# A change to a kernel

A Trainium2 kernel in Tile. Each change is traced through the code before it is run; then its result is given, and at the end why.

## The reference

~~~python
import numpy as np
import jax
import jax.numpy as jnp
def _softmax(x, axis=-1):
    return jax.nn.softmax(x, axis=axis)
def _gelu(x):
    return jax.nn.gelu(x, approximate=True)
def _silu(x):
    return jax.nn.silu(x)
def _sigmoid(x):
    return jax.nn.sigmoid(x)
def _layernorm(x, axis=-1, eps=1e-05):
    m = jnp.mean(x, axis=axis, keepdims=True)
    v = jnp.var(x, axis=axis, keepdims=True)
    return (x - m) / jnp.sqrt(v + eps)
def _scatter_add(tgt, idx, src, axis=0):
    return tgt.at[idx].add(src)
def _segment_sum(src, seg, n):
    return jax.ops.segment_sum(src, seg, n)
kernel_name = 'mk_macaron_d1_jaxref_r4_0aabdf'
def setup_inputs(seed: int=0):
    np.random.seed(seed)
    _w = jnp.asarray
    def _L0_attn_setup():
        import jax, jax.numpy as jnp
        import numpy as np
        import math
        D_MODEL = 512
        NUM_HEADS = 16
        HEAD_DIM = D_MODEL // NUM_HEADS
        key = jax.random.key(seed)
        k_x, k_wqkv, k_bqkv, k_wo, k_bo = jax.random.split(key, 5)
        B, S = (2, 512)
        scale = 1.0 / math.sqrt(D_MODEL)
        return {'x': jax.random.normal(k_x, (B, S, D_MODEL), dtype=jnp.float32), 'w_qkv': jax.random.normal(k_wqkv, (3 * D_MODEL, D_MODEL), dtype=jnp.float32) * scale, 'b_qkv': jax.random.normal(k_bqkv, (3 * D_MODEL,), dtype=jnp.float32) * 0.01, 'w_out': jax.random.normal(k_wo, (D_MODEL, D_MODEL), dtype=jnp.float32) * scale, 'b_out': jax.random.normal(k_bo, (D_MODEL,), dtype=jnp.float32) * 0.01}
    _L0_attn_in = _L0_attn_setup()
    def _L0_ffn_setup():
        import jax, jax.numpy as jnp
        import numpy as np
        BLOCK_SIZE = 32
        HIDDEN_SIZE = 512
        MLP_DIM = 4096
        NVFP4_LUT = jnp.array([0.0, 0.5, 1.0, 1.5, 2.0, 3.0, 4.0, 6.0, 0.0, -0.5, -1.0, -1.5, -2.0, -3.0, -4.0, -6.0], dtype=jnp.float32)
        def dequant_nvfp4(W_packed, scales, block=BLOCK_SIZE):
            N = W_packed.shape[0]
            low = W_packed & 15
            high = W_packed >> 4 & 15
            idx = jnp.stack([low, high], axis=-1).reshape(N, -1)
            vals = NVFP4_LUT[idx]
            K = vals.shape[1]
            vals = vals.reshape(N, K // block, block) * scales[:, :, None]
            return vals.reshape(N, K)
        key = jax.random.key(seed)
        ks = jax.random.split(key, 7)
        x = jax.random.normal(ks[0], (4, 32, HIDDEN_SIZE), dtype=jnp.float32)
        gate_W_packed = jax.random.randint(ks[1], (MLP_DIM, HIDDEN_SIZE // 2), 0, 64, dtype=jnp.int32)
        gate_scales = jax.random.uniform(ks[2], (MLP_DIM, HIDDEN_SIZE // BLOCK_SIZE), dtype=jnp.float32) * 0.1 + 0.001
        up_W_packed = jax.random.randint(ks[3], (MLP_DIM, HIDDEN_SIZE // 2), 0, 64, dtype=jnp.int32)
        up_scales = jax.random.uniform(ks[4], (MLP_DIM, HIDDEN_SIZE // BLOCK_SIZE), dtype=jnp.float32) * 0.1 + 0.001
        down_W_packed = jax.random.randint(ks[5], (HIDDEN_SIZE, MLP_DIM // 2), 0, 64, dtype=jnp.int32)
        down_scales = jax.random.uniform(ks[6], (HIDDEN_SIZE, MLP_DIM // BLOCK_SIZE), dtype=jnp.float32) * 0.1 + 0.001
        return {'x': x, 'gate_W_packed': gate_W_packed, 'gate_scales': gate_scales, 'up_W_packed': up_W_packed, 'up_scales': up_scales, 'down_W_packed': down_W_packed, 'down_scales': down_scales}
    _L0_ffn_in = _L0_ffn_setup()
    _d = {'L0_attn_x': _L0_attn_in['x'], 'L0_attn_w_qkv': _L0_attn_in['w_qkv'], 'L0_attn_b_qkv': _L0_attn_in['b_qkv'], 'L0_attn_w_out': _L0_attn_in['w_out'], 'L0_attn_b_out': _L0_attn_in['b_out'], 'L0_ffn_gate_W_packed': _L0_ffn_in['gate_W_packed'], 'L0_ffn_gate_scales': _L0_ffn_in['gate_scales'], 'L0_ffn_up_W_packed': _L0_ffn_in['up_W_packed'], 'L0_ffn_up_scales': _L0_ffn_in['up_scales'], 'L0_ffn_down_W_packed': _L0_ffn_in['down_W_packed'], 'L0_ffn_down_scales': _L0_ffn_in['down_scales']}
    _x0 = _d['L0_attn_x']
    _d['L0_attn_x'] = jax.random.normal(jax.random.fold_in(jax.random.key(seed), 1), (1, 2048, 512), dtype=_x0.dtype)
    del _x0
    return _d
def reference(L0_attn_x, L0_attn_w_qkv, L0_attn_b_qkv, L0_attn_w_out, L0_attn_b_out, L0_ffn_gate_W_packed, L0_ffn_gate_scales, L0_ffn_up_W_packed, L0_ffn_up_scales, L0_ffn_down_W_packed, L0_ffn_down_scales):
    def _L0_attn_ref(x, w_qkv, b_qkv, w_out, b_out):
        import jax, jax.numpy as jnp
        import numpy as np
        import math
        D_MODEL = 512
        NUM_HEADS = 16
        HEAD_DIM = D_MODEL // NUM_HEADS
        B, S, D = x.shape
        H, Hd = (NUM_HEADS, HEAD_DIM)
        qkv = jnp.einsum('bsd,ed->bse', x, w_qkv) + b_qkv
        qkv = qkv.reshape(B, S, 3, H, Hd)
        q = jnp.transpose(qkv[:, :, 0], (0, 2, 1, 3))
        k = jnp.transpose(qkv[:, :, 1], (0, 2, 1, 3))
        v = jnp.transpose(qkv[:, :, 2], (0, 2, 1, 3))
        scores = jnp.einsum('bhqd,bhkd->bhqk', q, k) / math.sqrt(Hd)
        causal = jnp.triu(jnp.full((S, S), -jnp.inf, dtype=scores.dtype), k=1)
        scores = scores + causal[None, None]
        attn = jax.nn.softmax(scores, axis=-1)
        out = jnp.einsum('bhqk,bhkd->bhqd', attn, v)
        out = jnp.transpose(out, (0, 2, 1, 3)).reshape(B, S, D)
        return jnp.einsum('bsd,ed->bse', out, w_out) + b_out
    def _L0_ffn_ref(x, gate_W_packed, gate_scales, up_W_packed, up_scales, down_W_packed, down_scales):
        import jax, jax.numpy as jnp
        import numpy as np
        BLOCK_SIZE = 32
        HIDDEN_SIZE = 512
        MLP_DIM = 4096
        NVFP4_LUT = jnp.array([0.0, 0.5, 1.0, 1.5, 2.0, 3.0, 4.0, 6.0, 0.0, -0.5, -1.0, -1.5, -2.0, -3.0, -4.0, -6.0], dtype=jnp.float32)
        def dequant_nvfp4(W_packed, scales, block=BLOCK_SIZE):
            N = W_packed.shape[0]
            low = W_packed & 15
            high = W_packed >> 4 & 15
            idx = jnp.stack([low, high], axis=-1).reshape(N, -1)
            vals = NVFP4_LUT[idx]
            K = vals.shape[1]
            vals = vals.reshape(N, K // block, block) * scales[:, :, None]
            return vals.reshape(N, K)
        B, S, H = x.shape
        xt = x.reshape(B * S, H)
        Wg = dequant_nvfp4(gate_W_packed, gate_scales)
        Wu = dequant_nvfp4(up_W_packed, up_scales)
        Wd = dequant_nvfp4(down_W_packed, down_scales)
        gate = jnp.einsum('th,nh->tn', xt, Wg)
        up = jnp.einsum('th,nh->tn', xt, Wu)
        gelu = jnp.tanh(0.7978845608028654 * (gate + 0.044715 * gate ** 3)) * gate * 0.5 + gate * 0.5
        inter = gelu * up
        out = jnp.einsum('tn,hn->th', inter, Wd)
        return out.reshape(B, S, H)
    x = L0_attn_x
    x = x + 0.5 * _L0_ffn_ref(_layernorm(x, axis=-1), L0_ffn_gate_W_packed, L0_ffn_gate_scales, L0_ffn_up_W_packed, L0_ffn_up_scales, L0_ffn_down_W_packed, L0_ffn_down_scales)
    x = x + _L0_attn_ref(_layernorm(x, axis=-1), L0_attn_w_qkv, L0_attn_b_qkv, L0_attn_w_out, L0_attn_b_out)
    x = x + 0.5 * _L0_ffn_ref(_layernorm(x, axis=-1), L0_ffn_gate_W_packed, L0_ffn_gate_scales, L0_ffn_up_W_packed, L0_ffn_up_scales, L0_ffn_down_W_packed, L0_ffn_down_scales)
    return x
_drawn_inputs = setup_inputs
def setup_inputs(seed=0):
    import zlib
    import numpy as np
    out = dict(_drawn_inputs(seed))
    spreads = {}
    factors = {'L0_attn_w_qkv': 8.0, 'L0_attn_b_qkv': 8.0, 'L0_attn_w_out': 8.0, 'L0_attn_b_out': 200.0}
    for name, (base, spread) in spreads.items():
        noise = np.random.default_rng([zlib.crc32(name.encode()), seed]).standard_normal(out[name].shape)
        drawn = base * np.exp(spread * noise) if base else spread * noise
        out[name] = jnp.asarray(drawn.astype(out[name].dtype))
    for name, factor in factors.items():
        out[name] = (out[name] * factor).astype(out[name].dtype)
    return out
~~~

## The kernel

This version passes the check below. Parts that the changes do not touch are left out, as marked.

~~~python
import itertools
import math
from contextlib import ExitStack
import concourse.bass as bass
import concourse.tile as tile
from concourse import mybir
from concourse.masks import make_identity
from concourse._compat import with_exitstack
F32 = mybir.dt.float32
F16 = mybir.dt.float16
BF16 = mybir.dt.bfloat16
U32 = mybir.dt.uint32
# ... lines 13 to 15 left out
AX = mybir.AxisListType
P = 128
S = 2048
D = 512
H = 16
# ... lines 21 to 24 left out
NPAIR = H // 2
NQ = H // 4
EPS = 1e-5
STARTS = (0, 4, 12, 24)
MASKED = -1e30
@with_exitstack
def macaron_kernel(ctx: ExitStack, tc: tile.TileContext, x, packed, scales, wqk, bqk, wv, bv, wo, bo, out):
# ... lines 32 to 37 left out
    ps_one = ctx.enter_context(tc.tile_pool(name="ps_one", bufs=7, space=PSUM))
# ... lines 39 to 57 left out
    class Norm:
        def __init__(
            self, phase, tb, t_out, temp, on_act=(0, 1, 2, 3), on_pool=(), moments_on_act=False, power=False
        ):
# ... lines 62 to 66 left out
            if moments_on_act:
                total, square = column("total"), column("square")
                def sums():
                    for i in range(4):
                        nc.scalar.activation(temp(f"sum_{nm}_{i}"), tiles[i], AF.Identity, accum_out=total[:, i : i + 1])
                    nc.scalar.activation(total, total, AF.Identity, scale=-1.0 / D)
                def squares():
                    for i in range(4):
                        nc.scalar.activation(
                            temp(f"sq_{nm}_{i}"), tiles[i], AF.Square, bias=total[:, i : i + 1],
                            accum_out=square[:, i : i + 1],
# ... lines 78 to 105 left out
            def normalize(i):
                xn[i] = temp(f"xn_{nm}_{i}")
                if i in on_act:
                    nc.scalar.activation(xn[i], tiles[i], AF.Identity, bias=nbias[:, i : i + 1], scale=rstd[:, i : i + 1])
                else:
                    eng = nc.gpsimd if i in on_pool else nc.vector
                    eng.tensor_scalar(xn[i], tiles[i], mv[:, i, 0:1], rstd[:, i : i + 1], ALU.subtract, ALU.mult)
            def transpose(i):
                xnv = xn[i].rearrange("t (jc p b) -> t jc b p", jc=2, b=2)
                pt = ps_one.tile([P, 4, P], F32, tag="one", name=f"pt_{nm}_{i}")
                for k in range(4):
                    nc.tensor.transpose(pt[:, k, :], xnv[:, k // 2, k % 2, :], ident)
                nc.scalar.copy(t_out[:, :, i * P : (i + 1) * P], pt)
# ... lines 119 to 123 left out
        def steps(self):
            first, second = self.moments
            def rest():
                second()
                self.scales()
            return [first, rest] + self.tiles()
# ... lines 130 to 135 left out
    def ffn(phase, finish, behind, loads, ready=(), first_w=None):
        with tc.tile_pool(name=f"w{phase}", bufs=1) as wp, tc.tile_pool(name=f"dq{phase}", bufs=1) as dq, tc.tile_pool(
            name=f"act{phase}", bufs=1
        ) as ap:
            def load_codes(m, g, h):
# ... lines 141 to 143 left out
                if m < 2:
                    cols = slice(256 * h, 256 * h + 256)
# ... lines 146 to 179 left out
            class Rows:
                def __init__(self, g, h, w=None):
                    self.flat = weights(f"w_{phase}_{g}_{h}") if w is None else w
# ... lines 183 to 185 left out
                    if phase == 2 and w is None:
# ... lines 187 to 189 left out
                def steps(self, m):
                    w = self.w[:, m]
                    a11, a21, a12, a22, s3, s2, s4 = [w[:, i] for i in range(7)]
                    eng = nc.gpsimd
# ... lines 194 to 196 left out
                    ) + [
                        lambda: eng.tensor_tensor(s3, a11, a21, ALU.subtract),
                        lambda: eng.tensor_tensor(s2, a22, s3, ALU.subtract),
                        lambda: eng.tensor_tensor(a21, a21, a22, ALU.add),
                        lambda: eng.tensor_tensor(s4, a12, s2, ALU.subtract),
# ... lines 202 to 204 left out
                def inner_sums(self):
                    key = self.g, self.h
                    kept_sums[key] = store.tile([P, 4, 7, P], F32, tag=f"kept_sums_{key}", name=f"kept_sums_{key}")
                    steps = []
                    for part in (slice(0, 4), slice(4, 7)):
                        a11, a12, a21, a22 = [self.w[:, m, part, c, :] for m in range(2) for c in range(2)]
                        made = []
                        def make(k, x, y, op, part=part, made=made):
                            t = normed(f"inner_{phase}_{self.g}_{self.h}_{k}_{part.start}")
                            t = t[:, : (part.stop - part.start) * P].rearrange("p (i n) -> p i n", n=P)
                            made.append(t)
                            nc.gpsimd.tensor_tensor(t, x, made[k - 1] if y is None else y, op)
                            nc.sync.dma_start(out=kept_sums[key][:, k, part, :], in_=t)
                        steps += [
# ... lines 219 to 223 left out
                    return steps
# ... lines 225 to 228 left out
            def token_sums(tp):
                eng = nc.vector
                first = nc.gpsimd if phase == 2 and tp == 0 else eng
# ... lines 232 to 235 left out
                return [
                    lambda: first.tensor_tensor(t3, b22, b12, ALU.subtract),
                    lambda: eng.tensor_tensor(t2, t3, b11, ALU.add),
                    lambda: eng.tensor_tensor(b12, b12, b11, ALU.subtract),
                    lambda: eng.tensor_tensor(t4, b21, t2, ALU.subtract),
# ... lines 241 to 247 left out
            def pump(n):
                for _ in range(min(n, len(background))):
                    background.pop(0)()
# ... lines 251 to 255 left out
            def slot(g, rows, tp, sums, fill, rate, groups=()):
# ... lines 257 to 271 left out
                for m, done in ((0, gelu), (1, gated)):
# ... lines 273 to 277 left out
                    for i in ORDER:
                        ps = ps_one.tile([P, 512], F32, tag="one", name=f"{names[m]}{i}_{nm}")
                        product(ps, a[i], b[i])
                        if i == 1:
                            u2 = temp("u2")
                            nc.scalar.copy(u2, ps)
# ... lines 284 to 292 left out
                        elif i == 5:
                            u4 = temp("u4")
                            nc.scalar.copy(u4, ps)
# ... lines 296 to 306 left out
                        if groups:
                            run(groups.pop(0))
                        if sums:
                            sums.pop(0)()
                        if fill:
                            fill.pop(0)()
                return inter
            def down_pieces(g, tp, wd, inter):
# ... lines 315 to 317 left out
                eng, parts = (nc.gpsimd, 2) if phase == 1 else (nc.vector, 1)
                sums = []
                for q in range(parts):
                    cols = bass.ts(q, 512 // parts)
                    a11, a21, a12, a22, d3, d2, d4 = [t[:, :, cols] for t in (i0a, i0b, i1a, i1b, s3, s2, s4)]
                    sums += [
                        lambda o=d3, x=a11, y=a21: eng.tensor_tensor(o, x, y, ALU.subtract),
                        lambda o=a21, x=a21, y=a22: eng.tensor_tensor(o, x, y, ALU.add),
                        lambda o=d2, x=a21, y=a11: eng.tensor_tensor(o, x, y, ALU.subtract),
                        lambda o=d4, x=a12, y=d2: eng.tensor_tensor(o, x, y, ALU.subtract),
# ... lines 328 to 332 left out
                def piece(i, q):
                    nm = f"{phase}_{g}_{tp}_{q}"
                    ps = ps_one.tile([P, 2, 256], F32, tag="one", name=f"po{i}_{nm}")
# ... lines 336 to 343 left out
                    def from_bank(dst, other):
                        stt(dst, ps, 0.5, other, ALU.mult, ALU.add)
                    adder = nc.vector if (g, tp, q) == (NG - 1, 1, 1) else nc.gpsimd
                    def add(dst, other):
                        adder.tensor_tensor(dst, dst, other, ALU.add)
# ... lines 349 to 380 left out
            def down_steps(wd, g):
                steps = []
                for c in range(2):
                    steps += dequant_steps(2, g, c, *load_codes(2, g, c), lambda b, c=c: wd[:, 2 * c : 2 * c + 2, b, :])
                b11, b12, b21, b22, t3, t2, t4 = [wd[:, i] for i in range(7)]
                eng = nc.gpsimd
                return steps + [
                    lambda: eng.tensor_tensor(t3, b22, b12, ALU.subtract),
                    lambda: eng.tensor_tensor(b12, b12, b11, ALU.subtract),
                    lambda: eng.tensor_tensor(t2, b22, b12, ALU.subtract),
                    lambda: eng.tensor_tensor(t4, b21, t2, ALU.subtract),
                ]
            def run(steps):
                for f in steps:
# ... lines 395 to 401 left out
            if phase == 1:
# ... lines 403 to 409 left out
                n1 = Norm(
                    "f1", 1, xT[1], lambda nm: ap.tile([P, D], F32, tag=tags.pop(), name=nm, bufs=2),
                    on_act=(), on_pool=(0, 1),
                )
                gate, up = rows.steps(0), rows.steps(1)
# ... lines 415 to 418 left out
                for m in range(2):
                    second.load(m)
                    background += second.steps(m)
# ... lines 422 to 431 left out
            fill = ([], [])
            for g in range(NG):
                if g == 0:
                    first = [slot(g, rows, 0, *fill, 2, early)]
                    pump(1 << 30)
                else:
                    second = Rows(g, 1)
                    if phase == 1:
                        for m in range(2):
                            second.load(m)
                            background += second.steps(m)
                        rows.keep()
                    first = [slot(g, rows, 0, *fill, 2)]
# ... lines 445 to 453 left out
                first.append(slot(g, rows, 1, [], [], 1))
# ... lines 455 to 457 left out
                fill = down_pieces(g, 0, wd, [first[0], last[0]])
                if g + 1 < NG:
                    rows = Rows(g + 1, 0)
                    if phase == 1:
                        for m in range(2):
                            rows.load(m)
                            background += rows.steps(m)
# ... lines 465 to 469 left out
                last.append(slot(g, second, 1, *fill, 2))
                pump(1 << 30)
                fill = down_pieces(g, 1, wd, [first[1], last[1]])
            run(fill[0])
            groups = behind(normed)
            for piece in fill[1]:
                piece()
                if groups:
                    run(groups.pop(0))
# ... lines 479 to 486 left out
    def fetch(slot, pair):
        for k, (g, h, i) in enumerate(pair):
# ... lines 489 to 493 left out
    def outer_sums(b1, b2, ts, t4, eng):
        b11, b21, b12, b22 = b1[:, 0:2, :], b1[:, 2:4, :], b2[:, 0:2, :], b2[:, 2:4, :]
        s3, s2, s4 = ts[:, 0:2, :], ts[:, 2:4, :], t4[:, 0:2, :]
        return [
            lambda: eng.tensor_tensor(s3, b22, b12, ALU.subtract),
            lambda: nc.vector.tensor_tensor(s2, s3, b11, ALU.add),
            lambda: nc.vector.tensor_tensor(s4, b21, s2, ALU.subtract),
            lambda: eng.tensor_tensor(b12, b12, b11, ALU.subtract),
# ... lines 502 to 509 left out
    def second_ffn(finish, ready, slots):
        with tc.tile_pool(name="w2", bufs=1) as wp, tc.tile_pool(name="act2", bufs=1) as ap:
# ... lines 512 to 524 left out
            class Tokens:
# ... lines 526 to 531 left out
                def sums(self, x):
                    t3, t2, t4 = [self.ys[:, x, k, :] for k in range(3)]
                    if x < 2:
                        part = slice(256 * x, 256 * x + 256)
# ... lines 536 to 560 left out
            def pair(n, tokens, pieces, hooks):
# ... lines 562 to 565 left out
                def bank(k):
                    return ps_one.tile([P, 2, 256], F32, tag="one", name=f"{k}_{nm}")
# ... lines 568 to 574 left out
                for k, (g, h, i) in enumerate(pair_of(n)):
# ... lines 576 to 584 left out
                for y in order:
# ... lines 586 to 589 left out
                    if y == 1:
# ... lines 591 to 593 left out
                        nc.scalar.copy(u1, d)
                    elif y == 5:
# ... lines 596 to 598 left out
                        nc.scalar.copy(u5, f)
# ... lines 600 to 603 left out
                    elif y == 6:
                        product(d, 6)
                        u2 = taken("u2")
                        nc.scalar.copy(u2, d)
# ... lines 608 to 613 left out
                    else:
                        product(d, 4)
                        nc.scalar.copy(o[:, :, 1, :256], d)
# ... lines 617 to 620 left out
            def recombine(n):
                sums, gelus, gated = [], [], []
                half = n // NP
                for g, h, i in pair_of(n):
                    o = {j: outs.get((half, g, h, j)) for j in range(1, 8)}
                    def add(dst, other, eng=nc.vector):
                        sums.append(lambda: eng.tensor_tensor(dst, dst, other, ALU.add))
                    def done(row, second, t, g=g, h=h):
                        gelus.append(lambda: nc.scalar.activation(t[:, 0, :], t[:, 0, :], AF.Gelu_apprx_tanh))
# ... lines 630 to 637 left out
                        gated.append(gate)
# ... lines 639 to 661 left out
            def down(half, g):
# ... lines 663 to 675 left out
                def piece(i, q):
# ... lines 677 to 680 left out
                    if new:
                        pool, tag = (ps_acc, "acc") if key == "d" and (q == 0 or not final) else (ps_one, "one")
# ... lines 683 to 696 left out
                    def add(dst, other):
                        adder.tensor_tensor(dst, dst, other, ALU.add)
# ... lines 699 to 727 left out
            class Later:
# ... lines 729 to 739 left out
                def scales(self):
                    eng = nc.gpsimd
                    eng.tensor_scalar(self.rstd, self.mv[:, :, 1], EPS, None, ALU.add)
                    eng.tensor_tensor(self.rstd, self.rstd, expo, ALU.pow)
                    eng.tensor_scalar(self.nbias, self.mv[:, :, 0], -1.0, None, ALU.mult)
                    eng.tensor_tensor(self.nbias, self.nbias, self.rstd, ALU.mult)
                def normalize(self, i):
                    x_ = self.x[i]
                    nc.scalar.activation(
                        x_, x_, AF.Identity, bias=self.nbias[:, i : i + 1], scale=self.rstd[:, i : i + 1]
                    )
                def transpose(self, i):
                    xnv = self.x[i].rearrange("t (jc p b) -> t jc b p", jc=2, b=2)
                    pt = ps_one.tile([P, 4, P], F32, tag="one", name=f"pt_later_{i}")
                    for k in range(4):
                        nc.tensor.transpose(pt[:, k, :], xnv[:, k // 2, k % 2, :], ident)
                    nc.scalar.copy(self.tiles[i // 4][:, :, (i % 4) * P : (i % 4 + 1) * P], pt)
# ... lines 757 to 760 left out
            def at(half, n, step, *steps):
                hooks.setdefault((half * NP + n, step), []).extend(steps)
            def call(f, *args):
                return lambda: f(*args)
# ... lines 765 to 779 left out
            for i, place in enumerate(where):
# ... lines 781 to 798 left out
            for n in range(2 * NP + 1):
                mine = {k: hooks.pop((n, k), []) for k in range(7)}
# ... lines 801 to 804 left out
                if n == 2 * NP:
                    pieces.pop(0)()
                    for f in mine[1] + mine[4] + mine[6] + down_sums[:2]:
                        f()
                    pieces.pop(0)()
# ... lines 810 to 814 left out
                if n + 4 < 2 * NP:
                    mine[6].append(call(fetch, slot(n + 4), pair_of(n + 4)))
                due = n % 7
                plan = [[], []]
                if pieces:
                    for k, f in enumerate(down_sums):
                        if due == (1, 1, 2, 3)[k]:
                            mine[(2, 5, 2, 2)[k]].append(f)
# ... lines 823 to 827 left out
                if n == NP:
                    pieces.pop(0)()
                if n == NP + 6:
                    for q in range(2):
                        residual[q] = res.tile([P, 4, D], F32, tag=f"xq{q}", name=f"xq_second_{q}")
                        nc.sync.dma_start(out=residual[q].rearrange("p t n -> p (t n)"), in_=away[:, q, :])
                if due == 6:
                    assert not pieces
                    down_sums, pieces = down(n // NP, n % NP // 7)
    def attention(xT, xT_f, wqk_wv, next_w):
        with tc.tile_pool(name="aw", bufs=1) as aw, tc.tile_pool(name="qk", bufs=1) as qkp, tc.tile_pool(
            name="pp", bufs=4
        ) as pp, tc.tile_pool(name="an", bufs=2) as an:
            wqk_sb, wv_sb, bv_sb = qkv_views(wqk_wv)
            wo_bo = weights("wo_bo")
            wo_sb = wo_bo[:, : 4 * D].rearrange("p (u n) -> p u n", u=4)
            bo_sb = wo_bo[:, 4 * D : 5 * D]
            mrow = wo_bo[:, 5 * D :].bitcast(BF16)
            ones_b = aw.tile([P, P], BF16, tag="ones_b", name="ones_b")
# ... lines 847 to 859 stand in the diff
            nc.sync.dma_start(out=bo_sb, in_=bo.partition_broadcast(P))
            qT = [qkp.tile([P, S], F32, tag=f"qT{i}", name=f"qT{i}") for i in range(2)]
            kT = [qkp.tile([P, S], F32, tag=f"kT{i}", name=f"kT{i}") for i in range(2)]
            split = [qkp.tile([P, 4, 64], BF16, tag=f"split{i}", name=f"split{i}") for i in range(2)]
            for t in split:
                nc.gpsimd.memset(t, 0.0)
            dens = [qkp.tile([P, 256], F32, tag=f"den{i}", name=f"den{i}") for i in range(2)]
            vals = qkp.tile([P, NT, NPAIR // 2, 2 * HD], F32, tag="vals", name="vals")
            ones_f = aw.tile([P, HD], F32, tag="ones_f", name="ones_f")
            nc.gpsimd.memset(ones_f, 1.0)
            def normed(nm):
                return an.tile([P, D], F32, tag="both", name=nm)
            norms = []
            for tb in (2, 3):
                xT.append(x_transposed("a", tb))
                norms += Norm("a", tb, xT[tb], normed).steps()
            def project_qk(u):
                w = wqk_sb
                def piece(tb, j):
                    ps = ps_one.tile([P, 512], F32, tag="one", name=f"pqk_{u}_{j}_{tb}")
# ... lines 880 to 887 left out
            def project_v(half):
                def piece(t2):
                    ps = ps_one.tile([P, 2, 256], F32, tag="one", name=f"pv_{half}_{t2}")
# ... lines 891 to 906 left out
            def project_out(u):
                def piece(t):
                    po = ps_one.tile([P, 512], F32, tag="one", name=f"pp_{u}_{t}")
# ... lines 910 to 914 left out
            def quadrant(p, a):
                r = 2 * (p % 2) + a
                return slice(HD * r, HD * r + HD)
            later, divisions = [], {}
            def at(steps, piece):
                divisions.setdefault(now + steps, []).append(piece)
            pending, avs = [], [None]
            def run_later(now):
                while later and later[0][0] <= now:
                    later.pop(0)[1]()
            def around(g, whole, diagonal):
                n = len(whole) if g + 1 < NB else len(whole) // 2
                return whole[:n] + diagonal + whole[n:]
            def maxima(p):
                q, k = qT[(p // 2) % 2], kT[(p // 2) % 2]
                for g in range(NB):
                    parts = an.tile([P, 2, 4, g + 1], F32, tag=f"parts{g}", name=f"parts_{p}_{g}")
                    whole = [(i, kb) for i in range(4) for kb in range(g)]
                    steps = around(g, whole, [(i, g) for i in (3, 2, 1, 0)])
# ... lines 934 to 957 stand in the diff
                            nmax = an.tile([P, 2, 4], F32, tag="nmax", name=f"nmax_{p}_{g}")
                            nc.vector.tensor_reduce(nmax, parts, AX.X, ALU.max, negate=True)
                            sp = split[g % 2]
                            left = nmax
                            for j in range(3):
                                piece = sp.rearrange("p i (a c) -> p a i c", c=HD)[:, :, :, j]
                                nc.gpsimd.tensor_copy(piece, left)
                                if j < 2:
                                    nxt = an.tile([P, 2, 4], F32, tag=f"left{j}", name=f"left{j}_{p}_{g}")
                                    nc.gpsimd.tensor_tensor(nxt, left, piece, ALU.subtract)
                                    left = nxt
                            def rows(g=g, sp=sp):
                                halves = (p % 2,) if p + 1 < NPAIR else (0, 1)
                                h = slice(64 * halves[0], 64 * halves[-1] + 64)
                                row = ps_one.tile([P, 512], BF16, tag="one", name=f"row_{p}_{g}")
                                for b in range(4):
                                    for i in halves:
# ... lines 975 to 981 stand in the diff
                    attnT[p // 2] = an.tile([P, S], F32, tag="attnT", name=f"attnT_{p // 2}", bufs=3)
                dst = attnT[p // 2]
                def order(g):
                    return around(g, list(range(4 * g)), list(range(4 * g, 4 * g + 4)))
                def columns(product, operand, off, **kw):
                    for a in range(2):
                        for h in range(2):
                            group = slice(HD * (2 * a + h), HD * (2 * a + h) + HD)
                            if off <= h * P:
                                dst_ = avs[0][group, product, :].rearrange("p (x n) -> p x n", x=2)
                                rhs = operand[:, a, :].rearrange("p (x y n) -> p x y n", x=2, y=2)[:, :, h, :]
                            elif off <= (2 + h) * P:
                                dst_ = avs[0][group, product, P:]
                                rhs = operand[:, a, (2 + h) * P : (3 + h) * P]
                            else:
                                continue
                            lhsT = ones_f if product else kw["v"][:, HD * a : HD * a + HD]
                            nc.tensor.matmul(
                                dst_, lhsT=lhsT, rhs=rhs, start=kw.get("start", False), stop=True, skip_group_check=True
                            )
                two, summed = [], []
                def denominators():
                    for operand, off in summed.pop(0):
                        columns(1, operand, off)
                def values(g, n, off, pt):
                    c = order(g)[n]
                    if n == 0:
                        avs[0] = ps_acc.tile([P, 2, 256], F32, tag="acc", name=f"av_{p}_{g}")
                    columns(0, pt, off, v=vals[:, c, p % 4, :], start=(n == 0))
                    last = n + 1 == len(order(g))
                    if (n > 0 and n % 2 == 0) or last:
                        denominators()
                    if last:
                        both = an.tile([P, 2, 256], F32, tag="both", name=f"both_{p}_{g}")
                        nc.scalar.copy(both, avs[0])
                        rc = dens[g % 2]
                        direct = p == NPAIR - 1
                        if not direct:
                            flat = store.tile([4, 256], F32, tag=f"flat{g % 2}", name=f"flat_{p}_{g}")
                            packs = an.tile([16, 64], F32, tag="packs", name=f"packs_{p}_{g}")
                            for r in range(4):
                                nc.sync.dma_start(out=flat[r : r + 1, :], in_=both[HD * r : HD * r + 1, 1, :])
                            nc.sync.dma_start(out=packs, in_=flat.rearrange("a (j n) -> (a j) n", j=4))
                        def inverse():
                            nc.vector.reciprocal(packs, packs)
                            back = store.tile([4, 256], F32, tag=f"back{g % 2}", name=f"back_{p}_{g}")
                            nc.sync.dma_start(out=back.rearrange("a (j n) -> (a j) n", j=4), in_=packs)
                            for r in range(4):
                                nc.sync.dma_start(out=rc[HD * r : HD * r + HD, :], in_=back[r].partition_broadcast(HD))
                        def chunk(j):
                            n = slice(j // 2 * P, j // 2 * P + P)
                            if direct and j % 2 == 0:
                                nc.vector.reciprocal(rc[:, n], both[:, 1, n])
                            for a in range(2):
                                r = slice(HD * (2 * a + j % 2), HD * (2 * a + j % 2) + HD)
                                nc.gpsimd.tensor_tensor(
                                    dst[quadrant(p, a), bass.ts(4 * g + j, P)], both[r, 0, n], rc[r, n], ALU.mult
                                )
                        if not direct:
                            at(4, inverse)
                        for j in range(4):
                            at((2 if direct else 8) + j, lambda j=j: chunk(j))
                def step(g, n, copied):
                    c = order(g)[n]
                    off = max(0, c - 4 * g) * P
# ... lines 1047 to 1049 left out
                    def rows_of(a):
                        return slice(HD * a, HD * a + HD) if copied else quadrant(p, a)
                    def maxrows(a):
                        r = rows_of(a)
                        ps[a] = ps_one.tile([P, 512], F32, tag="one", name=f"ps_{p}_{g}_{c}_{a}")
                        nc.tensor.matmul(
                            ps[a][:, off:],
                            lhsT=ones_b[r.start : r.start + 3, :],
                            rhs=mrow[r.start : r.start + 3, g * 512 + off : (g + 1) * 512],
                            start=True, stop=False,
                        )
                    def matmuls(a):
                        r = rows_of(a)
                        nc.tensor.matmul(
                            ps[a][:, off:],
                            lhsT=k[r, bass.ts(c, P)],
                            rhs=q[r, g * 512 + off : (g + 1) * 512],
                            start=False, stop=True,
                        )
# ... lines 1069 to 1090 stand in the diff
                            if g + 1 == NB and n + 1 == len(order(g)):
                                summed.append([(one, off_1), (other, off_2)])
                            else:
                                s = pp.tile([P, 2, 512], F32, tag="sum", name=f"sum_{p}_{g}_{n}", bufs=2)
                                eng = nc.vector if p + 1 == NPAIR or off_2 else nc.gpsimd
                                if off_1 < off_2:
                                    eng.tensor_copy(s[:, :, off_1:off_2], one[:, :, off_1:off_2])
                                for a in range(1 if eng is nc.vector else 2):
                                    heads = slice(0, 2) if eng is nc.vector else a
                                    eng.tensor_tensor(
# ... lines 1101 to 1110 stand in the diff
            now = 0
            def spread(*lists):
                out = [[] for _ in range(NB)]
                for pieces in lists:
                    n = len(pieces) // NB
                    for g in range(NB):
                        out[g] += pieces[n * g : n * g + n]
                return out
            def block_of(n):
                return max(g for g in range(NB) if STARTS[g] <= n)
            def after_step(diagonal, fill):
                nonlocal now
                now += 1
                run_later(now)
                for step in divisions.pop(now, ()):
                    step()
                if diagonal:
                    for _ in range(-(-len(fill[0]) // fill[1])):
                        fill[0].pop(0)()
                    fill[1] -= 1
            qk, v = project_qk(0), project_v(0)
            for piece in qk[:4]:
                piece()
                for step in norms[:3]:
# ... lines 1135 to 1144 stand in the diff
                for step in norms[:2]:
                    step()
                del norms[:2]
                if n >= 4 and (n - STARTS[block_of(n)]) % (block_of(n) + 1) == 0:
                    fill.pop(0)()
            assert not fill
            plan = {
                0: lambda: spread(project_qk(1)),
                2: lambda: spread(project_qk(2)),
                3: lambda: spread(project_out(0)),
                4: lambda: spread(project_v(1)[2:] + [lambda: None] * 2, project_qk(3)),
                5: lambda: spread(project_out(1)),
            }
            refill = {1: 2, 3: 3}
            nc.sync.dma_start(out=wqk_sb, in_=wqk[1])
            for p in range(NPAIR):
                if p in refill:
                    nc.sync.dma_start(out=wqk_sb, in_=wqk[refill[p]])
# ... lines 1163 to 1169 left out
                if p + 1 == NPAIR:
                    o2, o3 = project_out(2), project_out(3)
                    fills = [o2[:4], o2[4:8], o2[8:12] + o3[:4], []]
                    for i in range(4):
                        extra.setdefault(STARTS[3] + 1 + 2 * i, []).append(o3[4 + i])
                    for tb in range(2):
                        xT_f.append(x_transposed("f2", tb))
                        norm = Norm(
                            "f2", tb, xT_f[tb], lambda nm: an.tile([P, D], F32, tag="xn", name=nm), (), power=True
                        )
                        for i, step in enumerate(norm.steps()):
                            after = 2 + i if tb == 0 else (8, 9, 10, 11, 12, 12, 13, 13, 14, 15)[i]
                            extra.setdefault(STARTS[3] + after, []).append(step)
                ahead = maxima(p + 1) if p + 1 < NPAIR else iter(())
                if p + 2 == NPAIR:
                    for t in (qT, kT):
                        nc.sync.dma_start(out=t[0][0:64, :], in_=t[1][64:128, :])
                n = 0
                for steps in attend(p, 2 if p + 1 == NPAIR else 1):
                    if n in STARTS:
                        fill = [fills[STARTS.index(n)], 4]
                    if p == 0 and n < NT:
# ... lines 1192 to 1210 stand in the diff
                        n += 1
            assert not later
            xT_f += [x_transposed("f2_sums", tb) for tb in (2, 3)]
            for step in outer_sums(*xT_f, nc.vector) + inner_first(xT_f[0], xT_f[3]):
                step()
            while pending:
                pending.pop(0)()
            rest = o2[12:] + o3[8:12]
            for piece in rest[:4]:
                piece()
            for when in sorted(divisions):
                for step in divisions[when]:
                    step()
            for piece in rest[4:] + o3[12:]:
                piece()
    xT_a, xT_f, early = [], [], {}
    def norms_behind(temp):
        for tb in range(2):
            xT_a.append(x_transposed("a", tb))
        a, b = [Norm("a", tb, xT_a[tb], temp) for tb in range(2)]
        tiles = staggered(a, b)
        tiles[1].append(b.moments[1])
        tiles[2].append(b.scales)
# ... lines 1234 to 1310 left out
~~~

## The check

Each version is built for the chip and then run in the instruction-level simulator with its race detector on. The run must end, and the outputs must be finite and agree with the reference within bounds. A version can fail by a data race, a semaphore race, a deadlock, NaN or inf, wrong values, a read of memory that it has not written, or a refusal by the build. The simulator fills memory that was never written with NaN and refuses most reads of bytes that still belong to an earlier tile. Tile gives a tile its slot at its first write; tiles of one tag take their slots in the order in which the code first writes them, while other ready work may be reordered; a deadlock over slots is found when the kernel is built.

## Change 1, to the kernel above

~~~diff
--- before.py
+++ after.py
@@ -847,13 +847,12 @@
             nc.gpsimd.memset(ones_b, 1.0)
             identb = aw.tile([P, P], BF16, tag="identb", name="identb")
             make_identity(nc, identb)
-            mask_f = aw.tile([P, P], F32, tag="mask_f", name="mask_f")
+            mask_f = aw.tile([P, 512], F32, tag="mask_f", name="mask_f")
             nc.gpsimd.memset(mask_f, 0.0)
             nc.gpsimd.affine_select(
-                out=mask_f, in_=mask_f, compare_op=ALU.is_ge, fill=MASKED, base=0, pattern=[[-1, P]], channel_multiplier=1
+                out=mask_f[:, 3 * P :], in_=mask_f[:, 3 * P :], compare_op=ALU.is_ge, fill=MASKED, base=0,
+                pattern=[[-1, P]], channel_multiplier=1,
             )
-            mask_b = aw.tile([P, P], BF16, tag="mask_b", name="mask_b")
-            nc.gpsimd.tensor_copy(mask_b, mask_f)
             bqk_sb = aw.tile([P, 2, NQ], F32, tag="bqk", name="bqk_sb")
             nc.sync.dma_start(out=bqk_sb, in_=bqk)
             nc.sync.dma_start(out=wo_sb, in_=wo)
@@ -934,24 +933,22 @@
                     for i, kb in steps:
                         n = 512 if kb < g else (i + 1) * P
                         ps = [None, None]
-                        on_pe = p == 0 and kb == g
                         def matmuls(a):
                             r = quadrant(p, a)
                             ps[a] = ps_one.tile([P, 512], F32, tag="one", name=f"pm_{p}_{g}_{i}_{kb}_{a}")
                             nc.tensor.matmul(
                                 ps[a][:, :n], lhsT=q[r, bass.ts(4 * g + i, P)], rhs=k[r, kb * 512 : kb * 512 + n],
-                                start=True, stop=not on_pe,
+                                start=True, stop=True,
                             )
-                        def mask():
-                            if on_pe:
-                                for a in range(2):
-                                    nc.tensor.matmul(ps[a][:, n - P : n], lhsT=identb, rhs=mask_b, start=False, stop=True)
                         def rest(now):
                             for a in range(2):
-                                if kb == g and not on_pe:
-                                    own = ps[a][:, n - P : n]
-                                    nc.vector.tensor_tensor(own, own, mask_f, ALU.add)
-                                nc.vector.tensor_reduce(parts[:, a, i, kb : kb + 1], ps[a][:, :n], AX.X, ALU.max)
+                                most, scores = parts[:, a, i, kb : kb + 1], ps[a][:, :n]
+                                if kb == g:
+                                    nc.vector.tensor_tensor_reduce(
+                                        scores, scores, mask_f[:, 512 - n :], 1.0, MASKED, ALU.add, ALU.max, accum_out=most
+                                    )
+                                else:
+                                    nc.vector.tensor_reduce(most, scores, AX.X, ALU.max)
                             if (i, kb) == steps[-1]:
                                 finish(now)
                         def finish(now):
@@ -975,7 +972,7 @@
                                         nc.tensor.transpose(row[64 * i : 64 * i + 64, bass.ts(b, P)], sp[:, b, :], identb)
                                 nc.scalar.copy(mrow[h, bass.ts(g, 512)], row[h, :])
                             later.append((now + (6 if g + 1 == NB else 3), rows))
-                        yield matmuls, mask, rest, kb == g
+                        yield matmuls, rest, kb == g
             attnT = {}
             def attend(p, width):
                 if p % 2 == 0:
@@ -1069,22 +1066,17 @@
                     def rest():
                         pt = pp.tile([P, 2, 512], F32, tag="pt", name=f"pt_{p}_{g}_{c}")
                         scale = 1.0 / math.sqrt(HD)
-                        plain = off
+                        for a in range(2):
+                            nc.scalar.activation(pt[:, a, off:], ps[a][:, off:], AF.Exp, scale=scale)
                         if c >= 4 * g:
-                            plain = off + P
-                            own = pt[:, :, off:plain]
-                            for a in range(2):
-                                nc.scalar.copy(own[:, a], ps[a][:, off:plain])
+                            own = pt[:, :, off : off + P]
                             nc.gpsimd.affine_select(
-                                out=own, in_=own, compare_op=ALU.is_ge, fill=MASKED, base=0,
+                                out=own, in_=own, compare_op=ALU.is_ge, fill=0.0, base=0,
                                 pattern=[[0, 2], [1, P]], channel_multiplier=-1,
                             )
-                        if plain < 512:
-                            for a in range(2):
-                                nc.scalar.activation(pt[:, a, plain:], ps[a][:, plain:], AF.Exp, scale=scale)
-                        if plain > off:
-                            nc.scalar.activation(own, own, AF.Exp, scale=scale)
                         two.append((pt, off))
+                        pending.append(lambda args=(g, n, off, pt): values(*args))
+                    def tail():
                         if n % 2 == 1:
                             (one, off_1), (other, off_2) = two
                             two.clear()
@@ -1101,10 +1093,9 @@
                                         s[:, heads, off_2:], one[:, heads, off_2:], other[:, heads, off_2:], ALU.add
                                     )
                                 summed.append([(s, off_1)])
-                        pending.append(lambda args=(g, n, off, pt): values(*args))
                         if len(pending) > 2:
                             pending.pop(0)()
-                    return maxrows, matmuls, rest, c >= 4 * g
+                    return maxrows, matmuls, rest, tail, c >= 4 * g
                 for g in range(NB):
                     for n in range(0, len(order(g)), width):
                         yield [step(g, n + i, i > 0) for i in range(width)]
@@ -1135,10 +1126,9 @@
                     step()
                 del norms[:3]
             fill = qk[4:6] + v[:2] + qk[6:8] + v[2:]
-            for n, (matmuls, mask, rest, diagonal) in enumerate(maxima(0)):
+            for n, (matmuls, rest, diagonal) in enumerate(maxima(0)):
                 for a in range(2):
                     matmuls(a)
-                mask()
                 rest(now)
                 now += 1
                 run_later(now)
@@ -1192,19 +1182,20 @@
                         nc.gpsimd.tensor_tensor(xs[n], xs[n], bo_sb, ALU.add)
                     other = next(ahead, None)
                     for a in range(2):
-                        for maxrows, _, _, _ in steps:
+                        for maxrows, *_ in steps:
                             maxrows(a)
                         if other:
                             other[0](a)
                     for a in range(2):
-                        for _, matmuls, _, _ in steps:
+                        for _, matmuls, *_ in steps:
                             matmuls(a)
+                    for _, _, rest, _, _ in steps:
+                        rest()
                     if other:
-                        other[1]()
-                        other[2](now)
-                    for _, _, rest, _ in steps:
-                        rest()
-                    for _, _, _, diagonal in steps:
+                        other[1](now)
+                    for _, _, _, tail, _ in steps:
+                        tail()
+                    for *_, diagonal in steps:
                         after_step(diagonal, fill)
                         for step in extra.get(n, ()):
                             step()
~~~

### Trace

1. The hunks, in order.
- 847: `mask_f` grows from [P, P] to [P, 512] F32 in pool `aw`; `affine_select` covers columns 384:512 only; `mask_b` is removed.
- 934: in `maxima`, the PE mask matmul goes; diagonal steps use one `tensor_tensor_reduce` on `ps[a]` (pool `ps_one`, tag "one", 7 slots) with `accum_out` into `parts`.
- 975: `maxima` yields three items.
- 1069: Exp runs over `off:` first, and the diagonal block of `pt` is then filled with 0.0; `pending.append` moves up; `tail` is split off.
- 1101: `pending.pop` stays in `tail`; five items are returned.
- 1135: the `mask()` call is dropped.
- 1192: the order becomes attend `rest`, maxima `rest`, `tail`.

2. Mask contents. `memset(mask_f, 0.0)` writes all 512 columns, then the select rewrites the last 128. Its pattern index is taken relative to the slice, so it keeps j ≤ partition. With n = (i+1)·128, `mask_f[:, 512 - n :]` is 384: for i=0, 256: for i=1, 0: for i=3. The width equals n each time, and the triangle lands on columns n−128:n of `scores`, the query tile's own keys. Space: +1536 bytes −256 bytes per partition; the total cannot be formed from the printed lines.

3. Legality of `tensor_tensor_reduce`. The Trainium skill (PSUM — Partial Sum Buffer) allows VectorE one tensor input from PSUM and 4-byte writes there. `scores` is the only PSUM input, F32; `mask_f` is SBUF. `most` is F32 [P,1]. Read as scale 1.0 and seed MASKED, the max of a row includes its diagonal score, so the seed never wins. The signature is not printed. The values in `parts` equal those of the old add and reduce.

4. PSUM group. `start=True, stop=True` on a single matmul; `ps[a][:, :n]` is fully written before it is read. `identb` is still used by the transposes. The removed mask matmul takes along only its wait on `mask_b`.

5. What enters Exp. `maxrows` puts the sum of three bf16 pieces of `nmax` into `ps[a][:, off:]`, and `matmuls` adds k·q. `nmax` is the negated maximum over the causally allowed keys only, since the mask is added before the max. For c < 4g every entry is allowed and is ≤ about 0. For c ≥ 4g, columns off+128 onward belong to later query tiles and are allowed too. Columns off:off+128 hold the diagonal block, where key > query entries are not bounded by that maximum.

6. The old code copied that block out, filled it with MASKED, and only then ran `activation(own, own, AF.Exp)`. The new code runs `activation(pt[:, a, off:], ps[a][:, off:], AF.Exp, scale=scale)` on the unmasked block. Can the argument pass ln(FLT_MAX) ≈ 88.7?

7. Size of scores. The layernormed input has unit variance; `w_qkv` has standard deviation 8/√512, so q and k have about 8 per element if tokens are independent. q·k over 32 dims then has deviation 64·√32 ≈ 362, scaled by 1/√32 to 64. Query 0 has only key 0 allowed; the 127 other keys of tile 0 give differences of deviation about 90 each. About 16% exceed 88.7, in each of 16 heads.

8. Step 7 assumes independent tokens, which needs correcting. The codes lie in 0..63: the low nibble averages 0, the high nibble is 0, 0.5, 1, 1.5 with mean 0.75, times a scale near 0.05. Odd columns of every weight row therefore have mean ≈ 0.038. Gate and up share the term 0.038·Σ(odd x), deviation about 0.038·√128 ≈ 0.43 after the zero-mean constraint; the random part has deviation about √(256·8.6·0.0034) ≈ 2.7. So gelu(gate)·up has per-unit size near 5 and a small mean (about 0.09 from the shared term, plus roughly ±0.45 per token, as E[gelu] ≈ 1.05 times the up mean).

9. The down product: the random part is √(2048·8.6·0.0034)·5 ≈ 40; the part constant over hidden dims is 2048·0.038·0.45 ≈ 35 and is mostly removed by layernorm. The random part depends on the token through `inter`, where the token-independent mean is small against 5. The tokens remain largely distinct after layernorm, so step 7 holds in magnitude: many masked entries overflow, first at p=0, g=0, c=0.

10. Does inf spread? `affine_select(out=own, in_=own, ..., fill=0.0, pattern=[[0, 2], [1, P]], channel_multiplier=-1)` keeps j − partition ≥ 0, query ≥ key, and replaces the rest with 0.0. It selects and does not multiply, so an inf at a masked place is overwritten. The later readers, `columns` in `values` and the pair sum in `tail`, are traced after the select on the same tile, and Tile orders them. `columns` with off=128 reads h=1 as columns 128:256 and 384:512, h=0 as 256:384: all inside `off:`. The outputs stay finite.

11. The inf still exists in `pt`: it is produced by the activation and read by the select. The failure classes count NaN or inf "in an output or on the way". The Trainium skill does not say what Exp returns for a large finite input beyond a high saturation cubic, nor whether the simulator stops there. In fp32 arithmetic the result is inf.

12. Reordering and slots, width 1. One trip takes `ps[0]`, `pm[0]`, `ps[1]`, `pm[1]`: four of seven "one" slots, as before; readers are all traced within the trip. With width 2 (p=7) `other` is None and four slots are taken. No new cycle on "one".

13. Tag "pt", 4 slots. Width 1: `pending` holds 2 at entry; `rest` writes the third tile, `tail` pops one. Width 2, old code: append, pop, append, pop, at most 3 in `pending`. New code: two `rest` calls append, giving 4, the first `tail` pops to 3, the second to 2. Four live tiles fit 4 slots; trip k+1 reuses the slots whose `values` were traced in trip k. Their sum in `tail` was traced earlier still. No deadlock.

14. `two` and `summed`, width 2. Steps n (even), n+1: `tail(n)` does not sum and pops `values(n−2)`, whose `denominators()` needs the pair (n−4, n−3), already summed. `tail(n+1)` unpacks exactly two entries. The old code popped in the same positions: `values(n−2)` at step n. For `last`, `values(last)` pops at two steps later, after its sum. At the switch to p=7 `pending` holds 2, and the same sequence applies.

15. `other[1](now)` is now the maxima `rest`, matching the new tuple. `finish` still schedules `rows` through `later` at the same `now`; `mrow` is overwritten for p+1 at the same trip as before, after the `maxrows` traced earlier. Engine neighbours change only in trace order, with Tile supplying waits.

16. Weighing. Masks, slots and ordering close. The open item is the unmasked Exp: overflow to inf in `pt` is near certain for these inputs on the first diagonal block, on every schedule. The line that could rescue the version is the select with `fill=0.0`, which removes every inf before use, so a check of final outputs alone would pass. Since non-finite values on the way count, the forecast is a stop on inf at that activation or at the select that reads it; a build refusal of `tensor_tensor_reduce` ranks lower.

Verdict before the run: it produces NaN or inf (chance of passing: 35 in 100).

### Result

The version produced NaN or inf.

~~~text
NonfiniteError: dt.float32@ps_0_0_0_0_6529_set:[[512, 128], [1, 512]]_acted has 69 nonfinite elements, 0.10528564453125%
~~~

## Trying a fix

Step 16 of the trace found this fault, at the first diagonal block. The message's `ps_0_0_0_0` is p=0, g=0, c=0, a=0, and its 69 elements are 0.105% of the 128 × 512 activation output. A repair must bound the forbidden scores before Exp reads them.

~~~diff
--- before.py
+++ after.py
@@ -1068,4 +1068,7 @@
                         scale = 1.0 / math.sqrt(HD)
                         for a in range(2):
+                            if c >= 4 * g:
+                                own = ps[a][:, off : off + P]
+                                nc.vector.tensor_scalar(own, own, 64.0, None, ALU.min)
                             nc.scalar.activation(pt[:, a, off:], ps[a][:, off:], AF.Exp, scale=scale)
                         if c >= 4 * g:
~~~

The largest Exp argument in the block becomes 64/√32, about 11.3, so its result stays below 100,000; the select then writes 0.0 over forbidden entries. Allowed scores lie near or below 0 and keep their values. The clamp has one PSUM input, writes F32 and needs no new tile or slot. Left open are the unprinted name `ALU.min` and any wrong value from the new reduce that the stop hid; both look unlikely. Chance of passing: 87 in 100.

The patched version passed the check.

The pass confirms that bounding the forbidden block before Exp is enough, and that `ALU.min` and the new reduce hold in the same run; the patched version was not run on a chip. The patch removes the overflow in Exp, but it likely only quiets the check: by the code, the select writes 0.0 over every forbidden entry with or without the clamp, so `values` and the pair sum read the same numbers. It keeps one Exp per head and the later select with `fill=0.0`. It gives up the direct hand-over from TensorE to Exp on diagonal steps, where a VectorE clamp per head now stands between them.

## Why change 1 failed

The deciding rule comes from the run's message: a nonfinite activation result stops the run, before the select with `fill=0.0` can overwrite it. Before the change, the diagonal block was filled with `MASKED` before its Exp, so forbidden scores gave 0.

By the code, the select replaces exactly those entries before `values` and the pair sum read `pt`, so likely only the checker objects; a chip was not run.

The trace in hindsight. The trace reached the real cause. Steps 5 and 6 decided it, and step 9 named the first block. Step 7's "About 16% exceed 88.7" is said of query 0 only; later queries subtract a maximum over more keys, and the count of 69 is 0.85% of the 8128 masked entries. The result settles step 11's doubt: the simulator stops at the activation itself. Step 11 also quotes words that the check as printed does not contain, though the run bears them out. Step 3 guessed the unprinted signature of `tensor_tensor_reduce`; the patched version keeps that call and passed, so the build accepts it and its values are right.

To carry over. When a change moves a causal mask from before an Exp to after it, check whether the subtracted maximum covers the masked entries too; if it covers allowed keys only, estimate the score spread against the fp32 limit of about 88.7.
